# A change to a kernel

A Trainium2 kernel in Tile. Each change is traced through the code before it is run; then its result is given, and at the end why.

## The reference

~~~python
import numpy as np
import jax
import jax.numpy as jnp
def _softmax(x, axis=-1):
    return jax.nn.softmax(x, axis=axis)
def _gelu(x):
    return jax.nn.gelu(x, approximate=True)
def _silu(x):
    return jax.nn.silu(x)
def _sigmoid(x):
    return jax.nn.sigmoid(x)
def _layernorm(x, axis=-1, eps=1e-5):
    m = jnp.mean(x, axis=axis, keepdims=True)
    v = jnp.var(x, axis=axis, keepdims=True)
    return (x - m) / jnp.sqrt(v + eps)
def _scatter_add(tgt, idx, src, axis=0):
    return tgt.at[idx].add(src)
def _segment_sum(src, seg, n):
    return jax.ops.segment_sum(src, seg, n)
kernel_name = 'mk_adj_preln_d2_adj_512_650f68'
def setup_inputs(seed: int = 0):
    np.random.seed(seed)
    _w = jnp.asarray
    def _rec_inputs():
        import jax
        import jax.numpy as jnp
        _gk = jax.random.key(seed)
        x = -0.0005207 + 1.001 * jax.random.normal(jax.random.fold_in(_gk, 1), (2708, 512), jnp.float32)
        _w = (1.0 + jnp.arange(2708, dtype=jnp.float32)) ** -0.5
        _w = _w / _w.mean()
        _pij = jnp.clip(0.00590842 * _w[:, None] * _w[None, :], 0.0, 1.0)
        _a = jax.random.uniform(jax.random.fold_in(_gk, 2), (2708, 2708)) < _pij
        _af = _a.astype(jnp.float32)
        adj = _af
        return x, adj
    x, adj = _rec_inputs()
    def _L0_gnn_setup():
        import jax, jax.numpy as jnp
        import numpy as np
        NEG_INF = -10000000000.0
        LEAKY_ALPHA = 0.2
        key = jax.random.key(seed)
        k1, k2, k3, k4, k5 = jax.random.split(key, 5)
        N, F, H, D = (4096, 512, 8, 64)
        X = jax.random.normal(k1, (N, F), dtype=jnp.float32)
        A = jax.random.randint(k2, (N, N), 0, 2).astype(jnp.float32)
        W = jax.random.normal(k3, (H, F, D), dtype=jnp.float32) * (1.0 / np.sqrt(F))
        b = jnp.zeros((H, D), dtype=jnp.float32)
        a_self = jax.random.normal(k4, (H, D), dtype=jnp.float32) * (1.0 / np.sqrt(D))
        a_neigh = jax.random.normal(k5, (H, D), dtype=jnp.float32) * (1.0 / np.sqrt(D))
        return {'X': X, 'A': A, 'W': W, 'b': b, 'a_self': a_self, 'a_neigh': a_neigh}
    _L0_gnn_all = _L0_gnn_setup()
    _L0_gnn_in = {k: v for k, v in _L0_gnn_all.items() if k in ('W', 'b', 'a_self', 'a_neigh', )}
    del _L0_gnn_all
    def _L1_gnn_setup():
        import jax, jax.numpy as jnp
        import numpy as np
        N, D_IN, D_ATTN, STEPS, P_NUC, TAU = (4096, 512, 64, 2, 0.9, 1.0)
        LN_EPS = 1e-05
        def _xavier(key, shape):
            fan_in, fan_out = (shape[-2], shape[-1])
            lim = np.sqrt(6.0 / (fan_in + fan_out))
            return jax.random.uniform(key, shape, jnp.float32, -lim, lim)
        def _adj_from_feats(Xa, W1, W2, W3):
            Q = Xa @ W1
            K = Xa @ W3
            logits = Q @ W2 @ K.T / TAU
            idx = jnp.argsort(-logits, axis=1)
            vals = jnp.take_along_axis(logits, idx, axis=1)
            csum = jnp.cumsum(jax.nn.softmax(vals, axis=1), axis=1)
            k_i = jnp.sum(csum < P_NUC, axis=1) + 1
            ranks = jnp.arange(logits.shape[1])[None, :]
            keep_sorted = ranks < k_i[:, None]
            inv = jnp.argsort(idx, axis=1)
            keep = jnp.take_along_axis(keep_sorted, inv, axis=1)
            masked = jnp.where(keep, logits, -jnp.inf)
            return jax.nn.softmax(masked, axis=1)
        key = jax.random.key(seed)
        ks = jax.random.split(key, 9)
        return {'X': jax.random.normal(ks[0], (N, D_IN), jnp.float32), 'S': jax.random.uniform(ks[1], (N, N), jnp.float32), 'W1': _xavier(ks[2], (D_IN, D_ATTN)), 'W2': _xavier(ks[3], (D_ATTN, D_ATTN)), 'W3': _xavier(ks[4], (D_IN, D_ATTN)), 'U1': _xavier(ks[5], (STEPS, D_IN, D_IN)), 'U2': _xavier(ks[6], (STEPS, D_IN, D_IN)), 'U3': _xavier(ks[7], (STEPS, D_IN, D_IN)), 'gamma': jnp.ones((D_IN,), jnp.float32), 'beta': jnp.zeros((D_IN,), jnp.float32)}
    _L1_gnn_all = _L1_gnn_setup()
    _L1_gnn_in = {k: v for k, v in _L1_gnn_all.items() if k in ('W1', 'W2', 'W3', 'U1', 'U2', 'U3', 'gamma', 'beta', )}
    del _L1_gnn_all
    return {
        "x": x,
        "adj": adj,
        "L0_gnn_W": _L0_gnn_in["W"],
        "L0_gnn_b": _L0_gnn_in["b"],
        "L0_gnn_a_self": _L0_gnn_in["a_self"],
        "L0_gnn_a_neigh": _L0_gnn_in["a_neigh"],
        "L1_gnn_W1": _L1_gnn_in["W1"],
        "L1_gnn_W2": _L1_gnn_in["W2"],
        "L1_gnn_W3": _L1_gnn_in["W3"],
        "L1_gnn_U1": _L1_gnn_in["U1"],
        "L1_gnn_U2": _L1_gnn_in["U2"],
        "L1_gnn_U3": _L1_gnn_in["U3"],
        "L1_gnn_gamma": _L1_gnn_in["gamma"],
        "L1_gnn_beta": _L1_gnn_in["beta"],
    }
def reference(x, adj, L0_gnn_W, L0_gnn_b, L0_gnn_a_self, L0_gnn_a_neigh, L1_gnn_W1, L1_gnn_W2, L1_gnn_W3, L1_gnn_U1, L1_gnn_U2, L1_gnn_U3, L1_gnn_gamma, L1_gnn_beta):
    import jax
    import jax.numpy as jnp
    def _L0_gnn_ref(X, A, W, b, a_self, a_neigh):
        import jax, jax.numpy as jnp
        import numpy as np
        NEG_INF = -10000000000.0
        LEAKY_ALPHA = 0.2
        feats = jnp.einsum('nf,hfd->hnd', X, W)
        e_self = jnp.einsum('hnd,hd->hn', feats, a_self)
        e_neigh = jnp.einsum('hnd,hd->hn', feats, a_neigh)
        dense = e_self[:, :, None] + e_neigh[:, None, :]
        dense = jnp.where(dense >= 0, dense, LEAKY_ALPHA * dense)
        mask = NEG_INF * (1.0 - A)
        dense = dense + mask[None, :, :]
        attn = jax.nn.softmax(dense, axis=-1)
        out = jnp.einsum('hnm,hmd->hnd', attn, feats) + b[:, None, :]
        H, N, D = out.shape
        out = jnp.transpose(out, (1, 0, 2)).reshape(N, H * D)
        return jax.nn.relu(out)
    def _L1_gnn_ref(X, S, W1, W2, W3, U1, U2, U3, gamma, beta):
        import jax, jax.numpy as jnp
        import numpy as np
        N, D_IN, D_ATTN, STEPS, P_NUC, TAU = (4096, 512, 64, 2, 0.9, 1.0)
        LN_EPS = 1e-05
        def _xavier(key, shape):
            fan_in, fan_out = (shape[-2], shape[-1])
            lim = np.sqrt(6.0 / (fan_in + fan_out))
            return jax.random.uniform(key, shape, jnp.float32, -lim, lim)
        def _adj_from_feats(Xa, W1, W2, W3):
            Q = Xa @ W1
            K = Xa @ W3
            logits = Q @ W2 @ K.T / TAU
            idx = jnp.argsort(-logits, axis=1)
            vals = jnp.take_along_axis(logits, idx, axis=1)
            csum = jnp.cumsum(jax.nn.softmax(vals, axis=1), axis=1)
            k_i = jnp.sum(csum < P_NUC, axis=1) + 1
            ranks = jnp.arange(logits.shape[1])[None, :]
            keep_sorted = ranks < k_i[:, None]
            inv = jnp.argsort(idx, axis=1)
            keep = jnp.take_along_axis(keep_sorted, inv, axis=1)
            masked = jnp.where(keep, logits, -jnp.inf)
            return jax.nn.softmax(masked, axis=1)
        n = X.shape[0]
        S = S + jnp.eye(n, dtype=X.dtype)
        Rf = S / jnp.clip(S.sum(axis=1, keepdims=True), 1e-12)
        Rb = S / jnp.clip(S.sum(axis=0), 1e-12)[:, None]
        Xf, Xb, Xa = (X, X, X)
        Z = jnp.zeros_like(X)
        for s in range(STEPS):
            A = _adj_from_feats(Xa, W1, W2, W3)
            Xf = Rf @ Xf
            Xb = Rb @ Xb
            Xa = A @ Xa
            Z = Z + (Xf @ U1[s] + Xb @ U2[s] + Xa @ U3[s])
        Y = X + Z
        mu = Y.mean(axis=-1, keepdims=True)
        var = Y.var(axis=-1, keepdims=True)
        return (Y - mu) / jnp.sqrt(var + LN_EPS) * gamma + beta
    h = jnp.maximum(_layernorm(x, axis=-1), 0.0)
    x = x + _L0_gnn_ref(h, adj, L0_gnn_W, L0_gnn_b, L0_gnn_a_self, L0_gnn_a_neigh)
    h = jnp.maximum(_layernorm(x, axis=-1), 0.0)
    x = x + _L1_gnn_ref(h, adj, L1_gnn_W1, L1_gnn_W2, L1_gnn_W3, L1_gnn_U1, L1_gnn_U2, L1_gnn_U3, L1_gnn_gamma, L1_gnn_beta)
    return x
~~~

## The kernel

This version passes the check below. Parts that the changes do not touch are left out, as marked.

~~~python
import math
from contextlib import ExitStack
import concourse.bass as bass
import concourse.tile as tile
from concourse import mybir
from concourse.masks import make_identity
from concourse._compat import with_exitstack
F32 = mybir.dt.float32
BF16 = mybir.dt.bfloat16
I32 = mybir.dt.int32
U8 = mybir.dt.uint8
F32R = mybir.dt.float32r
AF = mybir.ActivationFunctionType
OP = mybir.AluOpType
AX = mybir.AxisListType
PSUM = bass.MemoryType.PSUM
DRAM = bass.MemoryType.DRAM
PE = mybir.EngineType.PE
ACT = mybir.EngineType.Activation
DVE = mybir.EngineType.DVE
SP = mybir.EngineType.SP
P = 128
LEAKY_ALPHA = 0.2
LN_EPS = 1e-5
P_NUC = 0.9
X_LO = math.exp(-4.0)
X_HI = 1.003
BISECT_STEPS = 28
GUESS = ((0.715, -0.82, 0.4), (0.711, -0.798, 0.392))
ABOUT = (0.88, 1.0, 1.12)
CURVE = 0.4
CAP = 0.06
AIM = (4.0, 8.0)
ROUNDS = (2, 4)
MORE_ROUNDS = 3
NEXT = (8, 16)
TINY = 2.0 ** -80
ROUND = 1.5 * 2.0 ** 23
# ... lines 39 to 58 left out
):
    nc = tc.nc
    N, D = x.shape
    H, _, DH = w_gat.shape
    DA = w1.shape[1]
    STEPS = u1.shape[0]
    assert D == H * DH == 512 and STEPS == 2 and DA == 64
    KD = D // P
    NT = -(-N // P)
    rows = [min(P, N - i * P) for i in range(NT)]
    cols = [slice(i * P, i * P + rows[i]) for i in range(NT)]
    NFULL = N // P
    NCH = -(-N // 512)
    CW = -(-(-(-N // NCH)) // 4) * 4
    chunks = [(c, min(c + CW, N)) for c in range(0, N, CW)]
    TG = 4
    tgroups = [list(range(g, min(g + TG, NT))) for g in range(0, NT, TG)]
    G = 2
    pairs = [list(range(g, min(g + G, NT))) for g in range(0, NT, G)]
    quads = [list(range(g, min(g + 2 * G, NT))) for g in range(0, NT, 2 * G)]
    dram = ctx.enter_context(tc.tile_pool(name="dram", bufs=1, space=DRAM))
    const = ctx.enter_context(tc.tile_pool(name="const", bufs=1))
    xb_d = dram.tile([N, D], F32, name="xb_d")
    va_d = dram.tile([N, D], F32, name="va_d")
    y_d = dram.tile([N, D], F32, name="y_d")
    kq_d = [dram.tile([P, 2, NT * P], F32, name=f"kq_d{s}") for s in range(STEPS)]
    s_d = dram.tile([NT * P, NT * P], F32, name="s_d")
    vhl_d = dram.tile([NT * P, 2, D], F32, name="vhl_d")
    fhl_d = dram.tile([NT * P, 2, D], F32, name="fhl_d")
    bhl_d = dram.tile([NT * P, 2, D], F32, name="bhl_d")
    tt_d = [dram.tile([P, KD, 2 * G * P], F32, name=f"tt_d{i}") for i in range(len(quads))]
    xa_d = dram.tile([N, D], F32, name="xa_d")
    en_d = dram.tile([H, N], F32, name="en_d")
    rank_d = dram.tile([NT * P], BF16, name="rank_d")
    ident = const.tile([P, P], F32, name="ident")
    make_identity(nc, ident)
    nhalf = const.tile([P, 1], F32, name="nhalf")
    nc.vector.memset(nhalf, -0.5)
    rsum = const.tile([P, NT], F32, name="rsum")
    csum = const.tile([P, NT], F32, name="csum")
    rinv = const.tile([P, NT], F32, name="rinv")
    cinv = const.tile([P, NT], F32, name="cinv")
    ratio = const.tile([P, NT], F32, name="ratio")
    def row_bcast(ap, n):
        return bass.AP(tensor=ap.tensor, offset=ap.offset, ap=[[0, P], [1, n]])
    def moments(pool, src, pr):
        st = pool.tile([P, 6], F32, name="ln_st")
        mv = pool.tile([P, 2], F32, name="ln_mv")
        rs = pool.tile([P, 1], F32, name="ln_rs")
        nc.vector.bn_stats(st[:pr], src)
        nc.vector.bn_aggr(mv[:pr], st[:pr])
        nc.gpsimd.tensor_scalar(rs[:pr], mv[:pr, 1:2], LN_EPS, None, op0=OP.add)
        nc.gpsimd.tensor_tensor(rs[:pr], rs[:pr], nhalf[:pr], OP.pow)
        return mv[:pr, 0:1], rs[:pr]
    def transposed(pool, psum, src, pr, name):
        pt = psum.tile([P, KD, P], F32, name="t")
        for k in range(KD):
            nc.tensor.transpose(pt[:, k, :pr], src[:pr, k * P:(k + 1) * P], ident[:pr, :pr])
        dst = pool.tile([P, KD, P], F32, name=name)
        nc.scalar.copy(dst[:, :, :pr], pt[:, :, :pr])
        return dst
    kw = const.tile([P, KD, 2 * DA], F32, name="kw")
    def project(pool, pk, v_t, t, s, bufs=None):
        pr = rows[t]
        for k in range(KD):
            nc.tensor.matmul(pk[:, :pr], lhsT=kw[:, k, :], rhs=v_t[:, k, :pr], start=(k == 0), stop=(k == KD - 1))
        big = pool.tile([P, P], F32, name="kq_b", bufs=bufs)
        hl = pool.tile([P, 2, P], F32, name="kq_hl", bufs=bufs)
# ... lines 127 to 135 left out
    def split_rows(pool, eng, x, t, to):
        pr = rows[t]
        hl = pool.tile([P, 2, D], F32, name="split_hl")
        if pr < P:
            nc.gpsimd.memset(hl, 0.0)
        nc.vector.tensor_scalar(hl[:pr, 0].bitcast(I32), x.bitcast(I32), -4096, None, op0=OP.bitwise_and)
        eng.tensor_tensor(hl[:pr, 1], x, hl[:pr, 0], op=OP.subtract)
        nc.gpsimd.dma_start(out=to[t * P:(t + 1) * P], in_=hl)
    C = 1.0 - LEAKY_ALPHA
    DV = DH + 1
    HG = 4
    hgroups = [list(range(g, min(g + HG, H))) for g in range(0, H, HG)]
    NB = -(-NT // TG)
# ... lines 149 to 152 left out
    with ExitStack() as l0:
        big = l0.enter_context(tc.tile_pool(name="l0", bufs=1))
        fw = big.tile([P, NT, H, DV], F32, name="fw")
        kk = big.tile([P, NT, H], F32, name="kk")
        b_b = big.tile([P, D], F32, name="b_b")
        fsum = big.tile([P, D], F32, name="fsum")
        lone = big.tile([P, NT], F32, name="lone")
        lone_n = big.tile([P, NT], F32, name="lone_n")
        cpart = big.tile([P, NT, len(tchunks)], F32, name="cpart")
        nc.sync.dma_start(out=b_b, in_=row_bcast(b_gat, D))
        beta_b = big.tile([P, D], F32, name="beta_b")
        nc.sync.dma_start(out=beta_b, in_=row_bcast(beta, D))
        with tc.tile_pool(name="l0w", bufs=1) as wp, tc.tile_pool(name="l0p", bufs=2) as pp, \
                tc.tile_pool(name="l0ps", bufs=2, space=PSUM) as ps:
            def cleared(t):
                pr = rows[t]
                xt = pp.tile([P, D], F32, name="xt", bufs=3)
                nc.sync.dma_start(out=xt[:pr], in_=x[cols[t], :])
                h = pp.tile([P, D], F32, name="h", bufs=3)
                mean, rs = moments(pp, xt[:pr], pr)
                nc.vector.tensor_scalar(h[:pr], xt[:pr], mean, rs, op0=OP.subtract, op1=OP.mult)
                nc.gpsimd.tensor_scalar(h[:pr], h[:pr], 0.0, None, op0=OP.max)
                return h
            hts = [cleared(t) for t in range(min(2, NT))]
            w_sb = wp.tile([P, KD, D], F32, name="w_sb")
# ... lines 178 to 182 left out
            wa = wp.tile([P, KD, 2 * H], F32, name="wa")
            for i, vec in enumerate((a_self, a_neigh)):
                v_b = pp.tile([P, D], F32, name="v_b")
                nc.sync.dma_start(out=v_b, in_=row_bcast(vec, D))
                for k in range(KD):
                    prod = pp.tile([P, D], F32, name="prod")
# ... lines 189 to 193 left out
            w1_sb = wp.tile([P, KD, DA], F32, name="w1_sb")
            w2_sb = wp.tile([DA, DA], F32, name="w2_sb")
            w1_t = wp.tile([DA, KD, P], F32, name="w1_t")
            nc.sync.dma_start(out=w1_sb, in_=w1.rearrange("(k p) a -> p k a", p=P))
            nc.sync.dma_start(out=w2_sb, in_=w2)
            pw_t = ps.tile([P, KD, P], F32, name="tp")[:DA]
# ... lines 200 to 202 left out
            pw = ps.tile([P, D], F32, name="pf")[:, :KD * DA].rearrange("p (k a) -> p k a", k=KD)
# ... lines 204 to 206 left out
            hs = wp.tile([P, KD, NT], F32, name="hs")
            for t in range(NT):
                pr = rows[t]
                h = hts[t]
                pt = ps.tile([P, KD, P], F32, name="tp")
                h_t = pp.tile([P, KD, P], F32, name="h_t")
# ... lines 213 to 219 left out
                pf = ps.tile([P, D], F32, name="pf")
                pe = ps.tile([P, 2 * H], F32, name="pe")
# ... lines 222 to 229 left out
                if t % TG == 0:
                    es = pp.tile([P, TG, H], F32, name="es")
# ... lines 232 to 234 left out
                if t % TG == TG - 1 or t == NT - 1:
                    pr_t = ps.tile([TG * H, P], F32, name="pr_t")
                    nc.tensor.transpose(pr_t, es.rearrange("p t h -> p (t h)"), ident)
                    r_t = pp.tile([TG * H, P], F32, name="r_t")
# ... lines 239 to 245 left out
            hsum = wp.tile([P, KD], F32, name="hsum")
            nc.vector.tensor_reduce(hsum, hs, axis=AX.X, op=OP.add)
            psum_f = ps.tile([P, D], F32, name="pf")
            for k in range(KD):
                hsum_b = pp.tile([P, P], F32, name="hsum_b")
# ... lines 251 to 254 left out
        adjp = l0.enter_context(tc.tile_pool(name="l0adj", bufs=2))
        rbp = l0.enter_context(tc.tile_pool(name="l0r", bufs=2))
        tp = l0.enter_context(tc.tile_pool(name="l0t", bufs=10))
        work = l0.enter_context(tc.tile_pool(name="l0work", bufs=2))
        small = l0.enter_context(tc.tile_pool(name="l0small", bufs=3))
        halves = l0.enter_context(tc.tile_pool(name="l0halves", bufs=1))
        ps_o = l0.enter_context(tc.tile_pool(name="l0pso", bufs=6, space=PSUM))
        ps_t = l0.enter_context(tc.tile_pool(name="l0pst", bufs=1, space=PSUM))
        def row_sums(t):
            pr = rows[t]
            arow = adjp.tile([P, N], F32, name="arow", bufs=1)
            nc.sync.dma_start(out=arow[:pr], in_=adj[cols[t], :])
            nc.scalar.activation(arow[:pr], arow[:pr], AF.Copy, accum_out=rsum[:pr, t:t + 1])
            nc.gpsimd.tensor_scalar(lone[:pr, t:t + 1], rsum[:pr, t:t + 1], 0.0, None, op0=OP.is_equal)
            nc.gpsimd.tensor_scalar(lone_n[:pr, t:t + 1], lone[:pr, t:t + 1], float(N), None, op0=OP.mult)
        def shares(grp, n0, cw):
            r_b = rbp.tile([P, HG, 512], F32, name="r_b")
            nc.sync.dma_start(
                out=r_b[:, :len(grp), :cw],
                in_=bass.AP(tensor=en_d.tensor, offset=en_d.offset + grp[0] * N + n0,
                            ap=[[0, P], [N, len(grp)], [1, cw]]))
            return r_b
        def finished(t, o_t, c0, bank, final):
# ... lines 278 to 280 left out
            def turned():
                xt = work.tile([P, D], F32, name="xt0", bufs=3)
                nc.sync.dma_start(out=xt[:pr], in_=x[cols[t], :])
                held.append(xt)
                for g, grp in enumerate(hgroups):
                    pn = bank(g)
                    pns.append(pn[:, :HG * DV].rearrange("p (h d) -> p h d", h=HG))
                    for i, hd in enumerate(grp):
                        nc.tensor.transpose(pns[g][:pr, i, :], o_t[:, hd, c0:c0 + pr], ident[:DV, :DV])
            def shared():
                den = small.tile([P, H], F32, name="den")
                rden = small.tile([P, H], F32, name="rden")
                o = work.tile([P, D], F32, name="o", bufs=3)
# ... lines 294 to 306 left out
            def normed():
                xt, o = held
                nc.vector.scalar_tensor_tensor(o[:pr], o[:pr], 0.0, xt[:pr], op0=OP.max, op1=OP.add)
                if final:
                    nc.vector.tensor_copy(xt[:pr], o[:pr])
                held.extend(moments(small, o[:pr], pr))
                if not final:
                    with_beta(o)
            def with_beta(o):
                xt = held[0]
                nc.gpsimd.tensor_add(xt[:pr], o[:pr], beta_b[:pr])
                nc.gpsimd.dma_start(out=xb_d[cols[t], :], in_=xt[:pr])
            def cleared():
                _, o, mean, rs = held
                v = work.tile([P, D], F32, name="v", bufs=3)
                held.append(v)
                nc.vector.tensor_scalar(o[:pr], o[:pr], mean, rs, op0=OP.subtract, op1=OP.mult)
                nc.scalar.activation(v[:pr], o[:pr], AF.Relu)
                nc.gpsimd.dma_start(out=va_d[cols[t], :], in_=v[:pr])
            def asked():
                v = held[4]
                pt = bank(0).rearrange("p (k d) -> p k d", k=KD)
                for k in range(KD):
                    nc.tensor.transpose(pt[:, k, :pr], v[:pr, k * P:(k + 1) * P], ident[:pr, :pr])
                v_t = work.tile([P, KD, P], F32, name="v_t", bufs=2)
                nc.scalar.copy(v_t[:, :, :pr], pt[:, :, :pr])
                if not final:
                    split_rows(halves, nc.gpsimd, v[:pr], t, vhl_d)
                project(halves, bank(1), v_t, t, 0, bufs=TG)
            def rest():
                split_rows(halves, nc.vector, held[4][:pr], t, vhl_d)
                with_beta(held[0])
            return [turned, shared, normed, cleared, asked] + [rest] * final
        later = {}
        for ci, tiles in enumerate(tchunks):
# ... lines 342 to 345 left out
            for t in range(NT):
                pr = rows[t]
                a_c.append(adjp.tile([P, 512], F32, name="a_c", bufs=NT + 2))
                nc.sync.dma_start(out=a_c[t][:pr, :cw], in_=adj_t[cols[t], n0:n1])
                s_c = small.tile([P, 512], F32R, name="s_c", bufs=4)
# ... lines 351 to 362 left out
            o_t = work.tile([DV, H, 512], F32, name="o_t", bufs=1)
            for grp, r_b in zip(hgroups, r_bs):
                po = [ps_o.tile([P, 512], F32, name="po")[:DV] for _ in grp]
                for t in range(NT):
                    pr = rows[t]
                    for i, hd in enumerate(grp):
                        e = tp.tile([P, 512], F32, name="e")
# ... lines 370 to 378 left out
            for i, t in enumerate(tiles):
                if final:
                    bank = lambda g: ps_o.tile([P, 512], F32, name="po")
                else:
                    bank = lambda g: ps_t.tile([P, 512], F32, name=f"pn{g}")
# ... lines 384 to 396 left out
        for v, inv in ((rsum, rinv), (csum, cinv)):
# ... lines 398 to 400 left out
    sides = const.tile([P, 2, G], F32, name="sides")
    nc.vector.memset(sides[:, 0], 0.0)
    nc.vector.memset(sides[:, 1], 1.0)
    powers = const.tile([P, STEPS, 2, G], F32, name="powers")
# ... lines 405 to 407 left out
    about = const.tile([P, STEPS, len(ABOUT), G], F32, name="about")
# ... lines 409 to 411 left out
    weights = const.tile([P, G + 1], F32, name="weights")
    for i in range(G + 1):
        nc.vector.memset(weights[:, i:i + 1], float(1 << i))
    NA = len(ABOUT)
    down = const.tile([P, 1], F32, name="down")
    below_d = const.tile([P, P], BF16, name="below_d")
    with tc.tile_pool(name="ramps", bufs=1) as pool:
        ones = pool.tile([P, P], F32, name="ones")
        across = pool.tile([P, P], F32, name="across")
        nc.vector.memset(ones, 1.0)
        nc.vector.tensor_tensor_scan(across, ones, ones, 0.0, OP.add, OP.bypass)
        nc.vector.scalar_tensor_tensor(ones, across, 1.0, ident, op0=OP.mult, op1=OP.mult, accum_out=down)
        nc.vector.tensor_scalar(below_d, across, down, None, op0=OP.is_lt)
    class Logits:
        def __init__(self, pools, s, grp, keys, rank):
            self.pools, self.s, self.grp, self.keys, self.rank = pools, s, grp, keys, rank
            self.p = []
        def queries(self):
            _, small, _ = self.pools
            self.q = []
            for t in self.grp:
                q = small.tile([P, 2, P], F32R, name="q_t", bufs=2 * G)
                for i in range(2):
                    nc.sync.dma_start(out=q[i * DA:(i + 1) * DA].bitcast(F32),
                                      in_=kq_d[self.s][DA:, :, t * P:(t + 1) * P])
                self.q.append(q)
        def products(self):
            wide, small, ps_l = self.pools
            for q, t in zip(self.q, self.grp):
                pr = rows[t]
                p = wide.tile([P, N], F32, name="p", bufs=4)
                for c0, c1 in chunks:
                    pl = ps_l.tile([P, 512], F32, name="t")
                    for i in range(2):
                        nc.tensor.matmul(pl[:, :c1 - c0], lhsT=q[:, i], rhs=self.keys[:, c0:c1],
                                         start=(i == 0), stop=(i == 1))
                    nc.scalar.copy(p[:pr, c0:c1], pl[:pr, :c1 - c0])
                self.p.append(p)
        def exp(self, looks=True):
# ... lines 451 to 453 left out
            self.sums = small.tile([P, 2, G], F32, name="sums")
            self.tot, self.half = self.sums[:, 0], self.sums[:, 1]
            self.pts = small.tile([P, NA, 3, G], F32, name="pts")
            self.th = small.tile([P, NA, G], F32, name="th_a")
            self.thr, self.top, self.cap = (small.tile([P, G], F32, name=n) for n in ("thr", "top", "cap"))
            self.nth = small.tile([P, NA, G], F32, name="nth", bufs=1)
            self.above = small.tile([P, NA, G], F32, name="above", bufs=1)
            self.signs = small.tile([P, NA, G], F32, name="signs", bufs=1)
# ... lines 462 to 465 left out
            nmx = small.tile([P, 2, G], F32, name="nmx1")
# ... lines 467 to 469 left out
            def over(i, func, **kw):
                pr = rows[self.grp[i]]
                junk = small.tile([P, N], U8, name="junk_a", bufs=1)
                nc.scalar.activation(junk[:pr], self.p[i][:pr], func, **kw)
            def root(i, pr):
                nc.scalar.mul(nmx[:pr, 1, i:i + 1], nmx[:pr, 0, i:i + 1], 0.5)
                over(i, AF.Exp, scale=0.5, bias=nmx[:pr, 1, i:i + 1], accum_out=self.half[:pr, i:i + 1])
            def full(i, pr):
                nc.scalar.activation(self.p[i][:pr], self.p[i][:pr], AF.Exp, bias=nmx[:pr, 0, i:i + 1],
                                     accum_out=self.tot[:pr, i:i + 1])
            def points():
                x0 = small.tile([P, 2, G], F32, name="x0")
# ... lines 482 to 492 left out
            def masses():
                gp.tensor_scalar(self.signs, self.signs, 0.5, 0.5 * N, op0=OP.mult, op1=OP.add)
                gp.tensor_tensor(self.signs, self.signs, self.th, op=OP.mult)
                gp.tensor_tensor(self.pts[:, :, 2], self.signs, self.above, op=OP.add)
# ... lines 497 to 500 left out
            if looks:
                steps.append(lambda: None)
                for i, t in enumerate(self.grp):
                    for j in range(NA):
                        for func, to in ((AF.Relu, self.above), (AF.Sign, self.signs)):
                            def look(i=i, j=j, pr=rows[t], func=func, to=to):
                                over(i, func, bias=self.nth[:pr, j, i:i + 1], accum_out=to[:pr, j, i:i + 1])
                            steps.append(look)
                steps.append(masses)
            return steps
    def search(lg, looked, early, late):
# ... lines 512 to 515 left out
        junk = wide.tile([P, -(-N // 4) * 2], F32, name="junk", bufs=1)
        junk_b = junk.bitcast(BF16)[:, :N]
        keep = [wide.tile([P, N], F32, name="keep") for _ in tiles]
        def vec(name, *shape, dtype=F32):
            return small.tile([P, *shape, G], dtype, name=name, bufs=1)
# ... lines 521 to 526 left out
        def aim(dst, th):
            v.scalar_tensor_tensor(dst, th, AIM[s], lg.cap, op0=OP.mult, op1=OP.min)
            v.scalar_tensor_tensor(dst, tot, 1.0 - P_NUC + CURVE, dst, op0=OP.mult, op1=OP.add)
            v.reciprocal(dst, dst)
        def mass(i, pr, th, dst):
            v.scalar_tensor_tensor(junk_b[:pr], ps_[i][:pr], th, ps_[i][:pr],
                                   op0=OP.is_ge, op1=OP.mult, accum_out=dst)
# ... lines 534 to 589 left out
        for rest in begun:
# ... lines 591 to 594 left out
        def choose():
            v.tensor_tensor(low, ends[:, 0, 2], thr, op=OP.is_lt)
            v.tensor_copy(kept[:, 0], ends[:, 1, 0])
            v.tensor_copy(kept[:, 1], ends[:, 1, 2])
            v.copy_predicated(kept[:, 0], low, ends[:, 0, 0])
            v.copy_predicated(kept[:, 1], low, ends[:, 0, 2])
            v.tensor_mul(th, kept[:, 0], kept[:, 0])
            v.tensor_mul(th, th, th)
        choose()
        vn = small.tile([P, G, nx], F32, name="vn", bufs=1)
        sn = small.tile([P, G, nx], F32, name="sn", bufs=1)
        left = vec("left")
        eighth = small.tile([P, G, nx // 8], F32, name="eighth", bufs=1)
        cut = vec("cut")
        den = small.tile([P, G], F32, name="den1")
# ... lines 610 to 614 left out
        flag = small.tile([P, 32], F32, name="flag", bufs=1)
        flag_t = small.tile([P, 32], F32, name="flag_t", bufs=1)
        code = small.tile([P, 1], F32, name="code", bufs=1)
        code_i = small.tile([P, 1], I32, name="code_i", bufs=1)
# ... lines 619 to 622 left out
        def kept_from(i, pr):
            v.scalar_tensor_tensor(keep[i][:pr], ps_[i][:pr], cut[:pr, i:i + 1], ps_[i][:pr],
                                   op0=OP.is_ge, op1=OP.mult, accum_out=den[:pr, i:i + 1])
        def kept_ranked(i, pr):
            v.tensor_scalar(junk_b[:pr], lg.rank[:pr], room[:pr, i:i + 1], TINY, op0=OP.is_ge, op1=OP.mult)
            v.scalar_tensor_tensor(junk_b[:pr], ps_[i][:pr], cut[:pr, i:i + 1], junk_b[:pr],
                                   op0=OP.subtract, op1=OP.is_ge)
            v.scalar_tensor_tensor(keep[i][:pr], junk_b[:pr], 1.0, ps_[i][:pr],
                                   op0=OP.mult, op1=OP.mult, accum_out=den[:pr, i:i + 1])
# ... lines 632 to 681 left out
        def finish(go):
# ... lines 683 to 694 left out
            rest = small.tile([P, G, nx], F32, name="rest", bufs=1)
# ... lines 696 to 776 left out
        rden = small.tile([P, G], F32, name="rden1")
        v.reciprocal(rden, den)
        return keep, rden
    big = ctx.enter_context(tc.tile_pool(name="big", bufs=1))
    va = big.tile([P, NT, D], F32, name="va")
    keys = big.tile([P, N], F32R, name="keys")
    for s in range(STEPS):
        last = s == STEPS - 1
        with ExitStack() as st:
            wide = st.enter_context(tc.tile_pool(name=f"s{s}wide", bufs=2, reuse_waits="tile"))
            sp = st.enter_context(tc.tile_pool(name=f"s{s}sp", bufs=4 if last else 3, reuse_waits="tile"))
            work = st.enter_context(tc.tile_pool(name=f"s{s}work", bufs=2, reuse_waits="tile"))
            up = st.enter_context(tc.tile_pool(name=f"s{s}u", bufs=2, reuse_waits="tile"))
            parts = None if last else st.enter_context(tc.tile_pool(name=f"s{s}parts", bufs=2, reuse_waits="tile"))
            small = st.enter_context(tc.tile_pool(name=f"s{s}small", bufs=2, reuse_waits="tile"))
            ps_t = st.enter_context(tc.tile_pool(name=f"s{s}pst", bufs=2, space=PSUM, reuse_waits="tile"))
            ps_a = st.enter_context(tc.tile_pool(name=f"s{s}psa", bufs=2, space=PSUM, reuse_waits="tile"))
            ps_s = st.enter_context(tc.tile_pool(name=f"s{s}pss", bufs=1, space=PSUM, reuse_waits="tile"))
# ... lines 795 to 798 left out
            if last:
                also = st.enter_context(tc.tile_pool(name="s1also", bufs=1))
            rank = also.tile([P, N], BF16, name="rank") if last else None
            def values():
                for t in range(NT):
                    nc.sync.dma_start(out=va[:rows[t], t, :], in_=(xa_d if last else va_d)[cols[t], :])
            if last:
                g_b = also.tile([P, D], F32, name="g_b")
                nc.sync.dma_start(out=g_b, in_=row_bcast(gamma, D))
            def part(half, b):
# ... lines 809 to 815 left out
                def product(c):
                    if c == 0:
                        half[:] = [ps_s.tile([P, D], F32, name=f"q{i}") for i in range(len(quad) if last else KD)]
                        if last and first:
                            across_t.append(work.tile([P, KD, 2 * G * P], F32, name="tt", bufs=1))
                            nc.sync.dma_start(out=across_t[-1][:, :, :w], in_=tt_d[b // 2][:, :, :w])
                    hl = sp.tile([P, 2, D], F32R, name="hl", bufs=3)
                    nc.sync.dma_start(out=hl.bitcast(F32), in_=hl_d[c * P:(c + 1) * P])
                    s_r = sp.tile([P, 2 * G * P], F32R, name="s_r")
                    nc.sync.dma_start(out=s_r[:, :w].bitcast(F32),
                                      in_=s_d[c * P:(c + 1) * P, quad[0] * P:quad[0] * P + w])
                    for j in range(len(half)):
                        for h in range(2):
                            if last:
                                nc.tensor.matmul(half[j], lhsT=s_r[:, j * P:(j + 1) * P], rhs=hl[:, h],
                                                 start=(c == 0 and h == 0), stop=False)
                            else:
                                nc.tensor.matmul(half[j][:, :w], lhsT=hl[:, h, j * P:(j + 1) * P], rhs=s_r[:, :w],
                                                 start=(c == 0 and h == 0), stop=(c == NT - 1 and h == 1))
                def across():
                    tt = work.tile([P, KD, 2 * G * P], F32, name="tt", bufs=1)
                    for k in range(KD):
                        nc.scalar.copy(tt[:, k, :w], half[k][:, :w])
                    nc.gpsimd.dma_start(out=tt_d[b // 2][:, :, :w], in_=tt[:, :, :w])
                    across_t.append(tt)
                def through(u, k, start):
                    if start and k == 0:
                        half[:] = [ps_s.tile([P, D], F32, name=f"q{i}") for i in range(len(quad))]
                    u_k = up.tile([P, D], F32, name="u_k", bufs=4 if last else 3)
                    nc.sync.dma_start(out=u_k, in_=u[k * P:(k + 1) * P, :])
                    for j in range(len(quad)):
                        nc.tensor.matmul(half[j], lhsT=across_t[-1][:, k, j * P:(j + 1) * P], rhs=u_k,
                                         start=(start and k == 0), stop=(k == KD - 1))
                def scaled(j, inv, to):
                    t = quad[j]
                    pr = rows[t]
                    x = work.tile([P, D], F32, name="xe", bufs=4)
                    nc.scalar.activation(x[:pr], half[j][:pr], AF.Copy, scale=inv[:pr, t:t + 1])
                    split_rows(parts, nc.vector, x[:pr], t, to)
                def summed(j, inv):
                    t = quad[j]
                    pr = rows[t]
                    if first:
                        z = work.tile([P, D], F32, name="z", bufs=6)
                        nc.sync.dma_start(out=z[:pr], in_=y_d[cols[t], :])
                        spread_z[t] = z
                    x = work.tile([P, D], F32, name="xe", bufs=2)
                    nc.scalar.activation(x[:pr], half[j][:pr], AF.Copy, scale=inv[:pr, t:t + 1])
                    z = spread_z[t]
                    nc.gpsimd.tensor_tensor(z[:pr], z[:pr], x[:pr], op=OP.add)
                js = range(len(quad))
                if last:
                    u, inv = (u1[0], rinv) if first else (u2[0], cinv)
                    steps += [lambda c=c: product(c) for c in range(NT)]
                    steps += [lambda k=k: through(u, k, False) for k in range(KD)]
                    steps += [lambda j=j: summed(j, inv) for j in js]
                    return steps
                cut = NT - NT // 5
                steps += [lambda c=c: product(c) for c in (range(cut) if first else range(cut, NT))]
                if not first:
                    steps.append(across)
                    for u, inv, to in ((u1[1], rinv, fhl_d), (u2[1], cinv, bhl_d)):
                        steps += [lambda k=k, u=u: through(u, k, True) for k in range(KD)]
                        steps += [lambda j=j, inv=inv, to=to: scaled(j, inv, to) for j in js]
                return steps
            across_t = []
            spread_z = {}
            def paced(steps, n):
                for step in steps[:n]:
                    step()
                del steps[:n]
            def attended(grp, keep, rden, fills, others, first=3):
                def turned(i, t, cs):
                    pr = rows[t]
                    pt = ps_t.tile([P, TG, P], F32, name="t")
                    at = work.tile([P, TG, P], F32, name="at")
                    for j, c in enumerate(cs):
                        nc.tensor.transpose(pt[:rows[c], j, :pr], keep[i][:pr, cols[c]], ident[:pr, :pr])
                    full = sum(rows[c] == P for c in cs)
                    for r, j0, j1 in ((P, 0, full), (rows[cs[-1]], full, len(cs))):
                        if j0 < j1:
                            nc.scalar.copy(at[:r, j0:j1, :pr], pt[:r, j0:j1, :pr])
                    return at
                steps = [(i, t, cs) for i, t in enumerate(grp) for cs in tgroups]
                at = turned(*steps[0])
                out_ = []
                for n, (i, t, cs) in enumerate(steps):
                    pr = rows[t]
                    nxt = turned(*steps[n + 1]) if n + 1 < len(steps) else None
                    if n >= first:
                        paced(fills, 1 + i if last else 1 if n > 8 else 2)
                    if cs[0] == 0:
                        pa = ps_a.tile([P, D], F32, name="a")
                    for j, c in enumerate(cs):
                        nc.tensor.matmul(pa[:pr], lhsT=at[:rows[c], j, :pr], rhs=va[:rows[c], c, :],
                                         start=(c == 0), stop=(c == NT - 1))
                    if not last or i or len(grp) == 1:
                        paced(others, 1)
                    if not last and i and cs[0] == TG:
                        out_[0] = transposed(up, ps_t, out_[0], rows[grp[0]], "v_t")
                    if cs[-1] == NT - 1:
                        x = work.tile([P, D], F32, name="yo" if last else "xa")
                        nc.scalar.activation(x[:pr], pa[:pr], AF.Copy, scale=rden[:pr, i:i + 1])
                        if last:
                            nc.gpsimd.tensor_tensor(x[:pr], x[:pr], spread_z.pop(t)[:pr], op=OP.add)
                        out_.append(x)
                    at = nxt
                    yield
                return out_
            def rest_of(work_):
                while True:
                    try:
                        next(work_)
                    except StopIteration as done_:
                        return done_.value
            def mixed(grp, xa, others, fills, final=False):
# ... lines 932 to 935 left out
                if final:
                    for i, t in enumerate(grp):
                        project(small, ps_t.tile([P, 512], F32, name="t"), v_t[i], t, s + 1)
                for n in (1, 0):
                    pz = [ps_a.tile([P, D], F32, name="a") for _ in grp]
                    for k in range(KD):
                        u_k = up.tile([P, D], F32, name="u_k", bufs=3)
# ... lines 943 to 948 left out
                    for i, t in enumerate(grp):
                        pr = rows[t]
                        y = work.tile([P, D], F32, name="yo", bufs=4)
# ... lines 952 to 955 left out
                    if n and not final:
                        for i, t in enumerate(grp):
                            project(small, ps_t.tile([P, 512], F32, name="t"), v_t[i], t, s + 1)
            def normed(t, y):
                pr = rows[t]
                mean, rs = moments(small, y[:pr], pr)
                xb = work.tile([P, D], F32, name="xw", bufs=2)
                nc.sync.dma_start(out=xb[:pr], in_=xb_d[cols[t], :])
                def rest():
                    nc.vector.scalar_tensor_tensor(y[:pr], y[:pr], mean, g_b[:pr], op0=OP.subtract, op1=OP.mult)
                    nc.vector.scalar_tensor_tensor(y[:pr], y[:pr], rs, xb[:pr], op0=OP.mult, op1=OP.add)
                    nc.gpsimd.dma_start(out=out[cols[t], :], in_=y[:pr])
                return rest
            def ranks():
                same = wide.tile([P, N], F32, name="keep")
                mask = wide.tile([P, N], F32, name="keep").bitcast(BF16)[:, :(NT + 1) * P]
                junk = wide.tile([P, -(-N // 4) * 2], F32, name="junk", bufs=1).bitcast(BF16)[:, :N]
                own = small.tile([P, NT], F32, name="own", bufs=1)
                rk = small.tile([P, NT], F32, name="rk", bufs=1)
                ramp = sp.tile([P, 2 * G * P], F32R, name="s_r")[:, :P]
# ... lines 976 to 978 left out
                for c0, c1 in chunks:
                    pl = ps_t.tile([P, 512], F32, name="t")
                    nc.tensor.matmul(pl[:, :c1 - c0], lhsT=ramp, rhs=keys[:, c0:c1], start=True, stop=True)
                    nc.scalar.copy(same[:, c0:c1], pl[:, :c1 - c0])
                for cs in tgroups:
                    pt = ps_t.tile([P, TG, P], F32, name="t")
# ... lines 985 to 990 left out
                def counted(ts):
                    for t in ts:
                        pr = rows[t]
                        w = t * P + pr
                        o = (NT - t) * P
                        nc.vector.scalar_tensor_tensor(junk[:pr, :w], same[:pr, :w], own[:pr, t:t + 1],
                                                       mask[:pr, o:o + w], op0=OP.is_equal, op1=OP.mult,
                                                       accum_out=rk[:pr, t:t + 1])
                def spread():
                    pt = ps_t.tile([P, TG, P], F32, name="t")
                    nc.tensor.transpose(pt[:NT, 0], rk, ident)
                    rk_t = small.tile([NT, P], BF16, name="rk_t", bufs=1)
                    nc.scalar.copy(rk_t, pt[:NT, 0])
                    nc.sync.dma_start(out=rank_d.rearrange("(t p) -> t p", p=P), in_=rk_t)
                    nc.sync.dma_start(out=rank, in_=row_bcast(rank_d, N))
# ... lines 1006 to 1009 left out
            NP = len(pairs)
            with tc.manual_schedule(engines={PE, ACT, DVE, SP}):
# ... lines 1012 to 1014 left out
                lg[0].products()
                steps = lg[0].exp(looks=False)
                if last:
                    counted()
                for step in steps:
                    step()
                half = []
                lg += [Logits(pools, s, grp, keys, rank) for grp in pairs[1:2]]
                lg[1].queries()
                for step in part(half, 0):
                    step()
                values()
                done = []
                ready = None
                looks, left = [], []
                for g in range(-1, NP):
                    fills = []
                    held = len(left)
                    paced(left, held // 2)
                    others = left + part(half, g + 2)
                    left = []
                    if g + 2 < NP:
                        lg[g + 2].products()
                    if g + 3 < NP:
                        lg.append(Logits(pools, s, pairs[g + 3], keys, rank))
                        lg[g + 3].queries()
                    norms = [normed(t, y) for t, y in done] if last else []
                    done = []
                    if g >= 0:
                        final = g == NP - 1 and not last
                        att = attended(pairs[g], *ready, fills, others, 3 if g else len(tgroups) + 1)
                    if g == 0:
                        paced(others, held - held // 2)
                        while looks:
                            next(att)
                            paced(looks, 2)
                    def early(g=g):
                        if g + 2 < NP:
                            fills.extend(lg[g + 2].exp())
                        return lambda: [rest() for rest in norms]
                    def late(g=g):
                        if g >= 0:
                            out_ = rest_of(att)
                            if last:
                                done.extend(zip(pairs[g], out_))
                            else:
                                mixed(pairs[g], out_, others, fills, final)
                            while others or fills:
                                paced(others, 2)
                                paced(fills, 1)
                            return
                        if last:
                            spread()
                        paced(fills, 5 + G * NA)
                        paced(others, len(others) if last else NT // 5 + 1 + KD)
                        looks.extend(fills)
                        left.extend(others)
                    if g + 1 < NP:
                        ready = search(lg[g + 1], g >= 0, early, late)
                    else:
                        for rest in norms:
                            rest()
                        late()
                if last:
                    for rest in [normed(t, y) for t, y in done]:
                        rest()
_INS = ['x', 'adj', 'adj_t', 'L0_gnn_W', 'L0_gnn_b', 'L0_gnn_a_self', 'L0_gnn_a_neigh',
        'L1_gnn_W1', 'L1_gnn_W2', 'L1_gnn_W3', 'L1_gnn_U1', 'L1_gnn_U2', 'L1_gnn_U3',
        'L1_gnn_gamma', 'L1_gnn_beta']
_OUTS = [((2708, 512), 'float32')]
def kernel(**inputs):
# ... lines 1086 to 1089 left out
    from concourse.bass_utils import run_bass_kernel_spmd as _run
    nc = _bacc.Bacc("TRN2", target_bir_lowering=False, num_devices=1)
    arrays, args = {}, []
    for name in _INS:
# ... lines 1094 to 1096 left out
        args.append(nc.dram_tensor(f"in_{name}_dram", a.shape, _mybir.dt.from_np(a.dtype), kind="ExternalInput").ap())
    for i, (shape, dtype) in enumerate(_OUTS):
        dt = _mybir.dt.from_np(_np.dtype(dtype))
        args.append(nc.dram_tensor(f"out_{i}_dram", shape, dt, kind="ExternalOutput").ap())
# ... lines 1101 to 1106 left out
~~~

## The check

Each version is built for the chip and then run in the instruction-level simulator with its race detector on. The run must end, and the outputs must be finite and agree with the reference within bounds. A version can fail by a data race, a semaphore race, a deadlock, NaN or inf, wrong values, a read of memory that it has not written, or a refusal by the build. The simulator fills memory that was never written with NaN and refuses most reads of bytes that still belong to an earlier tile. Tile gives a tile its slot at its first write; tiles of one tag take their slots in the order in which the code first writes them, while other ready work may be reordered; a deadlock over slots is found when the kernel is built. The race detector takes semaphore waits and drains, with what follows from them, as order. Queue order serves between TensorE's matmuls and transposes, except in the row-tile case below; on another engine it does not order a compute instruction's write after an earlier compute instruction's read, whatever the distance. It also counts as data races, when nothing orders them, two engines on one PSUM bank and 32-partition quadrant, reads included; two matmuls from different row tiles of one tiling mode into one bank and quadrant; and two Pool instructions in which different Q7 cores both read or both write the same 16 partitions, the cores being counted from each operand's start partition. A wait on an engine's compute instruction covers its earlier compute instructions. Most reads of SBUF or PSUM bytes last written under another tensor's name are refused, padding included.

## Change 1, to the kernel above

~~~diff
--- before.py
+++ after.py
@@ -846,12 +846,14 @@
                     for j in range(len(quad)):
                         nc.tensor.matmul(half[j], lhsT=across_t[-1][:, k, j * P:(j + 1) * P], rhs=u_k,
                                          start=(start and k == 0), stop=(k == KD - 1))
-                def scaled(j, inv, to):
-                    t = quad[j]
-                    pr = rows[t]
-                    x = work.tile([P, D], F32, name="xe", bufs=4)
-                    nc.scalar.activation(x[:pr], half[j][:pr], AF.Copy, scale=inv[:pr, t:t + 1])
-                    split_rows(parts, nc.vector, x[:pr], t, to)
+                def scaled(inv, to, now):
+                    for j, t in enumerate(quad):
+                        pr = rows[t]
+                        x = work.tile([P, D], F32, name="xe", bufs=4)
+                        nc.scalar.activation(x[:pr], half[j][:pr], AF.Copy, scale=inv[:pr, t:t + 1])
+                        pending.append(lambda x=x, t=t, pr=pr: split_rows(parts, nc.vector, x[:pr], t, to))
+                    if now:
+                        paced(pending, len(pending))
                 def summed(j, inv):
                     t = quad[j]
                     pr = rows[t]
@@ -870,15 +872,15 @@
                     steps += [lambda k=k: through(u, k, False) for k in range(KD)]
                     steps += [lambda j=j: summed(j, inv) for j in js]
                     return steps
-                cut = NT - NT // 5
-                steps += [lambda c=c: product(c) for c in (range(cut) if first else range(cut, NT))]
-                if not first:
-                    steps.append(across)
-                    for u, inv, to in ((u1[1], rinv, fhl_d), (u2[1], cinv, bhl_d)):
-                        steps += [lambda k=k, u=u: through(u, k, True) for k in range(KD)]
-                        steps += [lambda j=j, inv=inv, to=to: scaled(j, inv, to) for j in js]
+                if first:
+                    return [lambda c=c: product(c) for c in range(NT)]
+                steps.append(across)
+                for u, inv, to, now in ((u1[1], rinv, fhl_d, True), (u2[1], cinv, bhl_d, False)):
+                    steps += [lambda k=k, u=u: through(u, k, True) for k in range(KD)]
+                    steps.append(lambda inv=inv, to=to, now=now: scaled(inv, to, now))
                 return steps
             across_t = []
+            pending = []
             spread_z = {}
             def paced(steps, n):
                 for step in steps[:n]:
@@ -1026,13 +1028,10 @@
                 values()
                 done = []
                 ready = None
-                looks, left = [], []
+                looks = []
                 for g in range(-1, NP):
                     fills = []
-                    held = len(left)
-                    paced(left, held // 2)
-                    others = left + part(half, g + 2)
-                    left = []
+                    others = part(half, g + 2)
                     if g + 2 < NP:
                         lg[g + 2].products()
                     if g + 3 < NP:
@@ -1044,14 +1043,13 @@
                         final = g == NP - 1 and not last
                         att = attended(pairs[g], *ready, fills, others, 3 if g else len(tgroups) + 1)
                     if g == 0:
-                        paced(others, held - held // 2)
                         while looks:
                             next(att)
                             paced(looks, 2)
                     def early(g=g):
                         if g + 2 < NP:
                             fills.extend(lg[g + 2].exp())
-                        return lambda: [rest() for rest in norms]
+                        return lambda: [rest() for rest in norms] + [paced(pending, len(pending))]
                     def late(g=g):
                         if g >= 0:
                             out_ = rest_of(att)
@@ -1066,14 +1064,14 @@
                         if last:
                             spread()
                         paced(fills, 5 + G * NA)
-                        paced(others, len(others) if last else NT // 5 + 1 + KD)
+                        paced(others, len(others))
                         looks.extend(fills)
-                        left.extend(others)
                     if g + 1 < NP:
                         ready = search(lg[g + 1], g >= 0, early, late)
                     else:
                         for rest in norms:
                             rest()
+                        paced(pending, len(pending))
                         late()
                 if last:
                     for rest in [normed(t, y) for t, y in done]:
~~~

### Trace

1. The diff, hunk by hunk.
- Hunk 1: `scaled` loops over the whole quad, writes up to four `xe` tiles (pool `work`, `bufs=4`) from PSUM `half[j]` (tags `q0`..`q3`, pool `ps_s`, one slot each), and queues `split_rows` (tag `split_hl`, pool `parts`, DRAM `fhl_d`/`bhl_d`) in `pending`; it flushes only if `now`.
- Hunk 2: for step 0, a first part holds all `NT` products; a second part holds `across`, 4 `through`, `scaled(now=True)`, 4 `through`, `scaled(now=False)`. `pending` is new.
- Hunk 3: `left` and `held` go; `others = part(half, g + 2)`.
- Hunk 4: the `g == 0` pacing of `others` goes; the lambda from `early` also flushes `pending`.
- Hunk 5: `late` at `g = -1` runs all of `others`; the last trip flushes `pending` before `late()`.

2. Numbers. N = 2708, NT = 22, last tile 20 rows. `pairs` = 11, so NP = 11 and g runs from -1 to 10. `quads` = 6: five of 4 tiles and `[20, 21]`. `part` is called with b = 0 before the loop and b = g + 2 = 1..12. The head of `part` is left out; `tt_d[b // 2]` and `quad` point to quad b // 2 with `first` at even b, and b = 12 has no quad. So second parts fall at b = 1, 3, ..., 11, that is g = -1, 1, 3, 5, 7, 9.

3. Does the early `return` in `if first:` drop or repeat work? It returns only the products, so anything the unseen head put in `steps` is dropped for even b of step 0. For b = 12, if the head did not return early, the old code would have run `product(c)` on a quad that does not exist; the head therefore returns before this line. Whether `steps` is non-empty for step 0 is not printed; the `last` branch returns above and is untouched.

4. Accumulation groups. `product` has `start=(c == 0 and h == 0)`, `stop=(c == NT - 1 and h == 1)`. c = 0..21 all run in the first part now, where before 0..17 and 18..21 were split. `late` drains with `while others or fills`, so all 22 are traced before trip g + 1 runs `across`. Each `half[j]` is `[P, 512]` fp32, a full bank of its own, so no group's start clears another's bits. `across` reads `half[k][:, :w]`, exactly what the matmuls wrote.

5. Trip g = -1, step 0. b = 0 ran in full before the loop. `late` runs all 11 steps of b = 1: `across`, `through(u1[1], 0..3)`, `scaled(rinv, fhl_d, True)`, `through(u2[1], 0..3)`, `scaled(cinv, bhl_d, False)`. The first `scaled` writes `xe` tiles 1 to 4 and traces their four `split_rows` at once. The second writes tiles 5 to 8 into the same four slots; each waits on VectorE readers traced earlier, which depend only on tiles 1 to 4. Tiles 5 to 8 stay unread, held by `pending`.

6. Trip g = 0. Is `pending` flushed before `xe` is asked for again? `others` is b = 2, products only, with no `xe` write. `search(lg[1], True, early, late)` runs. The line that calls the lambda returned by `early` is left out. That lambda carries the `norms` rests, which hold the output DMA of the last step, so in that step it must be called from trip g = 1 on for the passing code to write `out`; an extra guard on `last` or `g` is not shown. It then traces the four splits of b = 1. The next `xe` write is in trip g = 1, after that flush.

7. Suppose the lambda were not reached in trip 0 before the next `scaled(now=True)`: tile 9 would want a slot whose readers are flushed only after tile 12. This needs the call to be missing in both trips 0 and 1; step 6 gives no printed ground for that.

8. Queue cycle under `manual_schedule` for PE, ACT, DVE, SP? The deferred VectorE instructions read `xe` (ScalarE writes of the previous trip) and write `split_hl`, 2 slots, whose previous reader is `nc.gpsimd.dma_start(out=to[...], in_=hl)`. Split 3 waits for the DMA of split 1, which for its data waits on split 1's two VectorE writes. Every wait points to an earlier traced instruction. The ScalarE write of tile 9 waits on a release traced one trip earlier, so no cycle forms.

9. PSUM release. `through(u2[1], 0, True)` allocates new `q0`..`q3`; the old ones are read by the activations in `scaled`, all traced before it. The closure captures `x`, `t`, `pr` by default argument and `to` from its own call of `scaled`; it never touches `half`, so the reassignment `half[:] = ...` in the next `product(0)` cannot change what the deferred split reads. At g = 0 the removed pacing formerly finished b = 1's leftovers before b = 2; now `late` at g = -1 leaves none.

10. Last trips. g = 9 runs b = 11, quad `[20, 21]`: `through` allocates 2 tiles, `scaled(False)` queues two splits. g = 10 takes the `else` branch, where the added `paced(pending, len(pending))` traces them before `late()`. Tile 21 has `pr = 20`; `split_rows` memsets `hl` on GpSimd before the partial write, so the full-tile DMA reads written bytes. `pending` ends empty, inside the `ExitStack`, so `parts` and `work` are still open. All 22 tiles of `fhl_d` and `bhl_d` are written before step 1 reads them, and the read follows through the DRAM tile's tracked dependency.

11. Is the flush inside a conditional block? `search` has branching code (`flag`, `code_i`, `finish`) that is left out. The `norms` rests at the same call site must run on every path, since they store `out`; the splits inherit that position. The `xe` tiles 5 to 8 live across the branch of their own trip and are read in the next; `done` tiles and `spread_z` tiles are held the same way, and no `xe` write lies between. The Trainium skill does not say how tiles behave across such blocks.

12. Neighbours and legality. The activations now stand back to back on ScalarE, reading four different banks and writing four different slots. The matmul that reuses bank `q0` needs its new tile's slot, released after the ScalarE read. No instruction, operand or pool size is new, so space does not grow.

13. Step 1 of the kernel (`last`). `left` was always empty there, since `late` paced `len(others)`; `pending` stays empty and `paced` on it does nothing. The lambda's return is now a longer list, with no printed use.

14. Weighing. No printed line leads to a fault. The riskiest new access is the deferred VectorE read of `xe` tiles across a trip; it is closed by the flush in the lambda of `early`, in a trip with no `xe` write, and by the final `paced(pending, len(pending))`. The remaining risk is a slot deadlock or a build refusal arising in unseen `search` lines. The forecast is a pass.

Verdict before the run: it passes the check (chance of passing: 80 in 100).

### Result

The version passed the check.

## Why change 1 passed

A near version produced NaN or inf:

~~~text
NonfiniteError: bhl_d_68 has 131072 nan elements, 100%
~~~

From that version to this one:

~~~diff
--- before.py
+++ after.py
@@ -1072,4 +1072,5 @@
                         for rest in norms:
                             rest()
+                        paced(pending, len(pending))
                         late()
                 if last:
~~~

The weak place is the deferral in `scaled`: with `now=False` the `split_rows` calls into `bhl_d` wait in `pending` until a later trip flushes them. In trips that call `search`, the lambda returned by `early` does it. The last trip, g = 10, takes the `else` branch and calls neither `search` nor `early`. Trip g = 9 runs `part(half, 11)` for quad `[20, 21]` and leaves two splits queued, so the added `paced(pending, len(pending))` before `late()` is the only line that traces them.

The near version lacks that line. Rows 2560 to 2815 of `bhl_d` are then never written: 2 tiles × 128 × 2 × 512 = 262144 elements. The message names `bhl_d` with 131072 NaN elements, 100%, which is one 128 × 2 × 512 tile. That matches the read `in_=hl_d[c * P:(c + 1) * P]` in `product` of the last step, likely at c = 20; the binding of `hl_d` is not printed. `fhl_d` is safe because its `scaled` has `now=True`. The kernel before the change had no `pending`: `scaled` called `split_rows` directly.

The rule comes from the code: a queued step becomes instructions only when it is called, for `pending` by `paced`, so every queue needs a flush after its last append. On a chip the read would take stale DRAM bytes (not run).

The trace in hindsight. Step 10 decided it: g = 9 queues two splits for quad `[20, 21]`, and the flush in the `else` branch traces them, the line that the near version lacks. Steps 2 and 3 inferred the left-out head of `part`; steps 6, 7 and 11 inferred the left-out call of the lambda in `search`. The pass settles these for this run: no slot cycle over `xe`, no build refusal over tiles held across the branch in `search`, and nothing needed was dropped by the early `return` in `if first:`.

To carry over. When a change defers writes into a list that a later loop trip flushes, find the last trip that appends and check that a flush follows it, above all where the final trip takes another branch and skips the usual callback.
